# A change to a kernel

A Trainium2 kernel in Tile. Each change is traced through the code before it is run; then its result is given, and at the end why.

## The inputs

From the reference program:

~~~python
kernel_name = 'mk_decoder_preln_d1_seqx_r4_e81e9e'
~~~

The reference program's inputs, by name, type and shape:

~~~text
x: float32 [16, 256, 256]
ctx_1024: float32 [16, 256, 256]
L0_attn_W_qkv: float32 [16, 256, 48]
L0_attn_W_out: float32 [16, 16, 256]
L0_xattn_ifgate_w: float32 [16, 768]
L0_xattn_ifgate_b: float32 [16]
L0_xattn_outnorm_w: float32 [256]
L0_ffn_router_w: float32 [256, 8]
L0_ffn_router_b: float32 [8]
L0_ffn_expert_up: float32 [8, 1024, 256]
L0_ffn_expert_down: float32 [8, 256, 1024]
~~~

## The kernel

This version passes the check below. Parts that the changes do not touch are left out, as marked.

~~~python
import math
from contextlib import ExitStack
import numpy as np
import concourse.bass as bass
import concourse.tile as tile
from concourse import mybir
from concourse.bass_utils import run_bass_kernel_spmd
from concourse.masks import make_identity
from concourse._compat import with_exitstack
F32 = mybir.dt.float32
I32 = mybir.dt.int32
SP, PE, ACT = mybir.EngineType.SP, mybir.EngineType.PE, mybir.EngineType.Activation
AF = mybir.ActivationFunctionType
ALU = mybir.AluOpType
AX = mybir.AxisListType
PSUM = bass.MemoryType.PSUM
P = 128
B, S, D = 16, 256, 256
NA, HA = 16, 16
NQ = NA // 4
NX, HX = 8, 32
E, FF = 8, 1024
SC = S // P
DC = D // P
FC = FF // P
GB = 8
UB = 4
TB = 256
HP = 32
PB = 3
UT = UB * SC
EARLY = 2
SUB = TB // P
REGION = B * S
TOKENS = B * S
ROW = D + E + 1
def halves(u):
    return (2 * u * UB * S - E * (P - 1)) // P + 1
HALF = [halves(1)]
PAIR = [(halves(2) - HALF[0] - E) // 2]
PAIR.append((halves(3) - HALF[0] - 2 * PAIR[0] - E) // 2)
PAIR.append((halves(4) - HALF[0] - 2 * sum(PAIR) - E) // 2)
HALF.append((2 * TOKENS + E * (P - 1)) // P - HALF[0] - 2 * sum(PAIR))
FIRST = HALF[0]
SECOND = FIRST + PAIR[0]
THIRD = SECOND + PAIR[1]
NBLK = THIRD + PAIR[2] + HALF[1]
UPS = 3
AHEAD = 4
CAP = 15.0
LN_EPS = 1e-5
NORM_EPS = 1e-6
BACKEND_EPS = 5e-5
@with_exitstack
def decoder_layer(
    ctx: ExitStack,
    tc: tile.TileContext,
    x: bass.AP,
    cx: bass.AP,
    wqkv: bass.AP,
    wout: bass.AP,
    wgate: bass.AP,
    bgate: bass.AP,
    onorm: bass.AP,
    wrout: bass.AP,
    brout: bass.AP,
    wup: bass.AP,
    wdown: bass.AP,
    out: bass.AP,
):
    nc = tc.nc
    const = ctx.enter_context(tc.tile_pool(name="const", bufs=1))
    xpool = ctx.enter_context(tc.tile_pool(name="x", bufs=1))
    dram = ctx.enter_context(tc.tile_pool(name="dram", bufs=1, space=bass.MemoryType.DRAM))
    nc.scalar.preload_act_table_set("natural_log_exp_and_others")
    xs = []
    for g in range(B // GB):
        xg = xpool.tile([P, GB, SC, ROW], F32, tag=f"x{g}", name=f"x{g}")
        xs.append(xg)
    def load(b):
        nc.sync.dma_start(out=xs[b // GB][:, b % GB, :, :D], in_=x[b].rearrange("(c p) d -> p c d", p=P))
    def xtile(b, c):
        return xs[b // GB][:, b % GB, c, :D]
    ident = const.tile([P, P], F32, name="ident")
    make_identity(nc, ident)
    ones = const.tile([P, P], F32, name="ones")
    nc.gpsimd.memset(ones, 1.0)
    earlier = const.tile([P, P], F32, name="earlier")
    nc.gpsimd.affine_select(
        out=earlier, in_=ones, compare_op=ALU.is_ge, fill=0.0, base=-1, pattern=[[1, P]], channel_multiplier=-1
    )
    mask_a = const.tile([P, S], F32, name="mask_a")
    nc.gpsimd.memset(mask_a, 0.0)
    nc.gpsimd.affine_select(
        out=mask_a[:, P:], in_=mask_a[:, P:], compare_op=ALU.is_ge, fill=-1e10, base=0,
        pattern=[[-1, P]], channel_multiplier=1,
    )
    gain = const.tile([P, D], F32, name="gain")
    wrout_sb = const.tile([P, DC, E], F32, name="wrout_sb")
    brout_sb = const.tile([P, E], F32, name="brout_sb")
    def counted(shape, pattern, base, by_partition, name):
        i = const.tile(shape, I32, name=f"{name}_i")
        nc.gpsimd.iota(i, pattern=pattern, base=base, channel_multiplier=by_partition)
        f = const.tile(shape, F32, name=name)
        nc.gpsimd.tensor_copy(f, i)
        return f
    regions = counted([P, E], [[REGION, E]], 0, 0, "regions")
    numbers = counted([P, SUB, E], [[P, SUB], [0, E]], 0, 1, "numbers")
# ... lines 109 to 111 left out
    token = counted([P, B * SC], [[P, B * SC]], 0, 1, "token")
    for g in range(B // GB):
        nc.gpsimd.tensor_copy(
            xs[g][:, :, :, D + E].rearrange("p b c -> p (b c)"), token[:, g * GB * SC : (g + 1) * GB * SC]
        )
    table = dram.tile([E * REGION + TB, ROW], F32, tag="table", name="table")
    acc = dram.tile([TOKENS + TB, D], F32, tag="acc", name="acc")
    free = const.tile([P, E], F32, name="free")
    nc.vector.tensor_copy(free, regions)
    given = const.tile([P, E], F32, name="given")
    nc.vector.memset(given, 0.0)
    def statistics(b, mv, rstd):
        for c in range(SC):
            st = lstm.tile([P, 6], F32, tag="st", name="st", bufs=4)
            nc.vector.bn_stats(st, xtile(b, c))
            nc.vector.bn_aggr(mv[:, c, :], st)
        nc.vector.tensor_scalar(rstd, mv[:, :, 1], LN_EPS, None, ALU.add)
        nc.scalar.activation(rstd, rstd, AF.Ln)
        nc.scalar.activation(rstd, rstd, AF.Exp, scale=-0.5)
    def normalized(xn, b, mv, rstd, engine=nc.gpsimd):
        for c in range(SC):
            engine.tensor_scalar(
                xn[:, c, :], xtile(b, c), mv[:, c, 0:1], rstd[:, c : c + 1], ALU.subtract, ALU.mult
            )
    def transposed(pool, src):
        ps = pool.tile([P, DC, S], F32, tag="t", name="ps_t")
        for dc in range(DC):
            for c in range(SC):
                nc.tensor.transpose(ps[:, dc, c * P : (c + 1) * P], src(c, dc), ident)
        return ps
    mixers = ExitStack()
    lstm = mixers.enter_context(tc.tile_pool(name="lstm", bufs=2))
    ps_t = ctx.enter_context(tc.tile_pool(name="ps_t", bufs=2, space=PSUM))
    ps_s = ctx.enter_context(tc.tile_pool(name="ps_s", bufs=6, space=PSUM))
    attention = ExitStack()
    att = attention.enter_context(tc.tile_pool(name="att", bufs=2, side="right"))
    big = attention.enter_context(tc.tile_pool(name="big", bufs=1, side="right"))
    wqk_in = lstm.tile([P, DC, 2 * NA * HA], F32, tag="mb", name="wqk_in")
    wv_sb = big.tile([P, DC, NA * HA], F32, tag="wv_sb", name="wv_sb")
    wout_sb = lstm.tile([P, 2, D], F32, tag="xn", name="wout_sb", bufs=3)
# ... lines 152 to 156 left out
    for b in range(2, B):
        load(b)
    nc.sync.dma_start(out=gain, in_=onorm.partition_broadcast(P))
    nc.sync.dma_start(out=wrout_sb, in_=wrout.rearrange("(c p) e -> p c e", p=P))
    nc.sync.dma_start(out=brout_sb, in_=brout.partition_broadcast(P))
    wqk_sb = big.tile([P, DC, NA, 2, HA], F32, tag="wqk_sb", name="wqk_sb")
    for dc in range(DC):
        (nc.scalar.copy if dc == 0 else nc.vector.tensor_copy)(
            wqk_sb[:, dc].rearrange("p n j h -> p j n h"),
            wqk_in[:, dc].rearrange("p (j n h) -> p j n h", j=2, h=HA),
        )
    vs, ks, mxs = [], [], []
    extra = const.tile([P, 1], F32, name="extra")
    nc.vector.tensor_reduce(extra, ident.rearrange("p (g h) -> p g h", h=HP)[:, :, HA], AX.X, ALU.add)
    for i in range(2):
        v = big.tile([P, SC, NA, HP], F32, tag=f"v{i}", name=f"v{i}")
        nc.gpsimd.memset(v, 0.0)
        nc.gpsimd.memset(v[:, :, :, HA : HA + 1], 1.0)
        vs.append(v)
        kt = big.tile([P, NQ, S], F32, tag=f"kt{i}", name=f"kt{i}")
        nc.scalar.copy(kt.rearrange("p q s -> p (q s)"), extra.to_broadcast([P, NQ * S]))
        ks.append(kt)
    for i in range(2):
        m = big.tile([P, SC, 4, HP], F32, tag=f"mxs{i}", name=f"mxs{i}")
        nc.gpsimd.memset(m, 0.0)
        mxs.append(m)
    wq = const.tile([P, SC, NA], F32, name="wq")
    def output_sums():
        ps = ps_t.tile([P, D], F32, tag="t", name="ps_wsum")
        for c in range(2):
            nc.tensor.matmul(ps, lhsT=ones, rhs=wout_sb[:, c, :], start=c == 0, stop=c == 1)
        own = const.tile([P, P // NA], F32, name="own")
        nc.vector.tensor_reduce(own, ident.rearrange("p (i l) -> p i l", l=NA), AX.X, ALU.add)
        for c in range(SC):
            wsel = big.tile([P, NA, P // NA], F32, tag="wsel", name="wsel")
            nc.vector.tensor_tensor(
                wsel, ps.rearrange("p (n c i) -> p c n i", n=NA, c=SC)[:, c],
                own[:, None, :].to_broadcast([P, NA, P // NA]), ALU.mult,
            )
            nc.vector.tensor_reduce(wq[:, c, :], wsel, AX.X, ALU.add)
    def step(f, *args):
        return lambda: f(*args)
    seq, quads = {}, {}
    def start1(b):
        mv = lstm.tile([P, SC, 2], F32, tag="mv1", name="mv1")
        rstd = lstm.tile([P, SC], F32, tag="rstd1", name="rstd1")
        statistics(b, mv, rstd)
        xn = lstm.tile([P, SC, D], F32, tag="xn", name="xn", bufs=3)
        normalized(xn, b, mv, rstd, nc.gpsimd if b else nc.vector)
        seq[b] = {"xn": xn}
    def turn1(b):
        xn = seq[b]["xn"]
        ps = transposed(ps_t, lambda c, dc: xn[:, c, dc * P : (dc + 1) * P])
        xnt = att.tile([P, DC, S], F32, tag="xnt", name="xnt", bufs=1)
        nc.scalar.copy(xnt, ps)
        seq[b]["xnt"] = xnt
    def project(b, half):
        xnt = seq[b]["xnt"]
        if half == 0:
            seq[b]["qt"] = att.tile([P, NQ, S], F32, tag="qt", name="qt")
        ps = ps_t.tile([P, 2, S], F32, tag="t", name="ps_qk")
# ... lines 218 to 234 left out
    def project_v(b):
        xnt = seq[b]["xnt"]
        ps = ps_t.tile([P, SC, D], F32, tag="t", name="ps_v")
        for c in range(SC):
            for dc in range(DC):
                nc.tensor.matmul(
                    ps[:, c, :], lhsT=xnt[:, dc, c * P : (c + 1) * P], rhs=wv_sb[:, dc, :],
                    start=dc == 0, stop=dc == DC - 1,
                )
        nc.scalar.copy(vs[b % 2][:, :, :, :HA], ps.rearrange("p c (n h) -> p c n h", n=NA))
    def rows(h):
        return slice(HP * h, HP * h + HP)
    def diagonals(p):
        for block in (p[:, :, :P], p[:, :, S:]):
            nc.gpsimd.affine_select(
                out=block, in_=block, compare_op=ALU.is_ge, fill=0.0, base=0,
                pattern=[[0, 4], [1, P]], channel_multiplier=-1,
            )
    def maxima(k):
        b, quad = divmod(k, NQ)
        qt, kt = seq[b]["qt"], ks[b % 2]
        ps = [ps_s.tile([P, 3 * P], F32, tag="s", name="ps_s") for _ in range(4)]
# ... lines 257 to 264 left out
        for h in range(4):
            for c, part in ((1, slice(0, S)), (0, slice(S, 3 * P))):
                n = part.stop - part.start
                masked = att.tile([P, S], F32, tag="masked", name="masked", bufs=1)
# ... lines 269 to 273 left out
    def queries(k):
        b, quad = divmod(k, NQ)
        mx = mxs[k % 2]
        ps = ps_t.tile([P, S], F32, tag="t", name="ps_mx")
        for c in range(SC):
            nc.tensor.transpose(
                ps[:, c * P : (c + 1) * P], mx[:, c].rearrange("p n h -> p (n h)"), ident
            )
        qa = att.tile([P, S], F32, tag="qa", name="qa", bufs=2)
        nc.vector.tensor_tensor(qa, ps, seq[b]["qt"][:, quad, :], ALU.add)
        quads[k]["qa"] = qa
    def weights(k):
        b, quad = divmod(k, NQ)
        kt, qa = ks[b % 2], quads[k]["qa"]
        p = att.tile([P, 4, 3 * P], F32, tag="p", name="p", bufs=PB)
        quads[k]["p"] = p
        ps = [ps_s.tile([P, 3 * P], F32, tag="s", name="ps_st") for _ in range(4)]
# ... lines 291 to 301 left out
    def values(k):
        b, quad = divmod(k, NQ)
        p, v = quads[k]["p"], vs[b % 2]
        if quad == 0:
            seq[b]["avt"] = att.tile([P, NQ, S], F32, tag="avt", name="avt", bufs=1)
        pa = ps_t.tile([P, S], F32, tag="t", name="ps_av")
# ... lines 308 to 319 left out
    def by_token(b):
        avt = seq[b]["avt"]
        for c in range(SC):
            ps = ps_t.tile([P, NA, HP], F32, tag="t", name="ps_o")
            for quad in range(NQ):
                nc.tensor.transpose(
                    ps[:, 4 * quad : 4 * quad + 4, :].rearrange("p n h -> p (n h)"),
                    avt[:, quad, c * P : (c + 1) * P], ident,
                )
            rs = att.tile([P, NA], F32, tag="rs", name="rs")
            nc.vector.reciprocal(rs, ps[:, :, HA])
            nc.vector.tensor_tensor(rs, rs, wq[:, c, :], ALU.mult)
            nc.vector.tensor_tensor(
                avs[b // GB][:, c, :, b % GB, :].rearrange("p h n -> p n h"),
                ps[:, :, :HA], rs[:, :, None].to_broadcast([P, NA, HA]), ALU.mult,
            )
        del seq[b]
    def reorder(g):
        outs = {}
        def gather(c, h0):
            if h0 == 0:
                outs[c] = lstm.tile([P, P, HA], F32, tag="mb", name="o")
            ps = ps_s.tile([P, P, 4], F32, tag="s", name="ps_r")
            for h in range(4):
                nc.tensor.transpose(
                    ps[:, :, h], avs[g][:, c, h0 + h, :, :].rearrange("p b n -> p (b n)"), ident
                )
            nc.scalar.copy(outs[c][:, :, h0 : h0 + 4], ps)
        def spread(c, i0, sc):
            ps = ps_s.tile([P, 4, GB, NA], F32, tag="s", name="ps_x")
            for i in range(4):
                nc.tensor.transpose(
                    ps[:, i].rearrange("p b n -> p (b n)"),
                    outs[c][:, (i0 + i) * NA + sc * 8 :, :][:, :8, :].rearrange("p l h -> p (l h)"),
                    ident,
                )
            at = c * 8 + i0
            dst = xs[g][:, :, sc, :D].rearrange("p b (n i) -> p b n i", i=NA)[:, :, :, at : at + 4]
            nc.vector.tensor_tensor(dst, ps.rearrange("p i b n -> p b n i"), dst, ALU.add)
        gathers = [step(gather, c, h0) for c in range(SC) for h0 in range(0, HA, 4)]
        spreads = [step(spread, c, i0, sc) for c in range(SC) for i0 in (0, 4) for sc in range(SC)]
        return gathers, spreads
    wg = lstm.tile([P, 2 * DC, 2, HP], F32, tag="wg", name="wg", bufs=1)
    nc.gpsimd.memset(wg, 0.0)
    wg_in = lstm.tile([P, 3 * DC, 2 * NX], F32, tag="wg_in", name="wg_in", bufs=1)
    nc.sync.dma_start(out=wg_in, in_=wgate)
    nc.vector.tensor_add(wg_in[:, DC : 2 * DC, :], wg_in[:, DC : 2 * DC, :], wg_in[:, 2 * DC :, :])
    nc.vector.tensor_copy(
        wg[:, :, :, :NX], wg_in[:, : 2 * DC, :].rearrange("p k (i n) -> p k i n", i=2)
    )
    bg = lstm.tile([P, 2], F32, tag="bg", name="bg", bufs=1)
    nc.gpsimd.memset(bg, 0.0)
    for j in range(UB):
        nc.sync.dma_start(out=bg[HP * j : HP * j + NX, :], in_=bgate.rearrange("(i n) -> n i", i=2))
    nc.vector.tensor_scalar(bg, bg, 2.0 / CAP, None, ALU.mult)
    less_cap = lstm.tile([P, 1], F32, tag="less_cap", name="less_cap", bufs=1)
    nc.gpsimd.memset(less_cap, -CAP)
    sumcol = lstm.tile([P, HP], F32, tag="sumcol", name="sumcol", bufs=1)
    nc.gpsimd.memset(sumcol, 0.0)
    nc.gpsimd.memset(sumcol[:, :1], 1.0)
    mix, unit = {}, {}
    def load2(b):
        cin = lstm.tile([P, SC, D], F32, tag="cin", name="cin", bufs=UB + 2)
        nc.sync.dma_start(out=cin, in_=cx[b].rearrange("(c p) d -> p c d", p=P))
        mix.setdefault(b, {})["cin"] = cin
    def start2(b):
        mv = lstm.tile([P, SC, 2], F32, tag="mv2", name="mv2")
        rstd = lstm.tile([P, SC], F32, tag="rstd2", name="rstd2")
        statistics(b, mv, rstd)
        xn = lstm.tile([P, SC, D], F32, tag="xn", name="xn2", bufs=3)
        normalized(xn, b, mv, rstd)
        mix.setdefault(b, {})["xn"] = xn
    def turn2(b):
        m = mix[b]
        m["qt"] = lstm.tile([P, DC, S], F32, tag="qt2", name="qt2", bufs=UB + 1)
        m["ct"] = lstm.tile([P, DC, S], F32, tag="ct2", name="ct2", bufs=UB + 1)
        ps = transposed(ps_t, lambda c, dc: m["cin"][:, c, dc * P : (dc + 1) * P])
        nc.vector.tensor_copy(m["ct"], ps)
        ps = transposed(ps_t, lambda c, dc: m["xn"][:, c, dc * P : (dc + 1) * P])
        nc.scalar.copy(m["qt"], ps)
    def gates(u):
        pg = ps_t.tile([P, 2, S], F32, tag="t", name="ps_g")
        for i in range(2):
            for k in range(2 * DC):
                for j in range(UB):
                    m = mix[u * UB + j]
                    nc.tensor.matmul(
                        pg[rows(j), i, :], lhsT=wg[:, k, i, :], rhs=m["qt" if k < DC else "ct"][:, k % DC, :],
                        start=k == 0, stop=k == 2 * DC - 1, tile_position=(0, HP * j), skip_group_check=True,
                    )
        r = lstm.tile([P, 2, S], F32, tag="r", name="r", bufs=1)
        for i in range(2):
            nc.scalar.activation(r[:, i, :], pg[:, i, :], AF.Exp, bias=bg[:, i : i + 1], scale=2.0 / CAP)
        nc.vector.tensor_scalar(r, r, 1.0, None, ALU.add)
        nc.vector.reciprocal(r, r)
        nl = r[:, 1, :]
        nc.scalar.activation(nl, nl, AF.Exp, bias=less_cap[:, 0:1], scale=2.0 * CAP)
        nc.scalar.activation(nl, nl, AF.Ln, bias=1.0)
        cs = lstm.tile([P, S], F32, tag="cs", name="cs", bufs=1)
        nc.vector.tensor_tensor_scan(cs, ones[:, :1].to_broadcast([P, S]), nl, 0.0, ALU.mult, ALU.add)
        a = lstm.tile([P, S], F32, tag="a", name="a", bufs=1)
        nc.vector.scalar_tensor_tensor(a, r[:, 0, :], -2.0 * CAP, cs, ALU.mult, ALU.add)
        mm = lstm.tile([P, S], F32, tag="mm", name="mm", bufs=1)
        nc.vector.tensor_tensor_scan(mm, a, a, -3.0e38, ALU.max, ALU.max)
        unit[u] = a, cs, mm
    def gates_out(u):
        a, cs, mm = unit[u]
        scratch = dram.tile([UB, NX, S], F32, tag=f"mm{u}", name=f"mm{u}")
        for j in range(UB):
            nc.sync.dma_start(out=scratch[j], in_=mm[HP * j : HP * j + NX, :])
        nc.vector.tensor_tensor(cs, cs, mm, ALU.subtract)
        unit[u] = a, cs, scratch
    def gates_by_token(u):
        a, cs, scratch = unit[u]
        ps = ps_t.tile([P, 2, SC, P], F32, tag="t", name="ps_g2")
        for i, rowed in enumerate((a, cs)):
            for c in range(SC):
                nc.tensor.transpose(ps[:, i, c, :], rowed[:, c * P : (c + 1) * P], ident)
        at = lstm.tile([P, SC, UB, NX], F32, tag="at", name="at")
        em = lstm.tile([P, SC, UB, NX], F32, tag="em", name="em")
        ps = ps.rearrange("p i c (j h) -> p i c j h", h=HP)[:, :, :, :, :NX]
        nc.vector.tensor_copy(at, ps[:, 0])
        nc.scalar.activation(em, ps[:, 1], AF.Exp, bias=less_cap[:, 0:1])
        nc.vector.tensor_scalar(em, em, BACKEND_EPS, None, ALU.add)
        unit[u] = at, em, scratch
    def maxima2(b):
        mb = lstm.tile([P, NX, S], F32, tag="mb", name="mb")
        nc.sync.dma_start(out=mb, in_=unit[b // UB][2][b % UB].partition_broadcast(P))
        mix[b]["mb"] = mb
        mix[b]["d"], mix[b]["ht"] = {}, {}
    def decay(b, dc):
        at, mb = unit[b // UB][0], mix[b]["mb"]
        d = lstm.tile([P, 4, 3 * P], F32, tag="d", name="d", bufs=PB)
        for h in range(4):
            n = 4 * dc + h
            j = b % UB
            nc.scalar.activation(d[:, h, :S], mb[:, n, :], AF.Exp, bias=at[:, 0, j, n : n + 1], scale=-1.0)
            nc.scalar.activation(d[:, h, S:], mb[:, n, P:], AF.Exp, bias=at[:, 1, j, n : n + 1], scale=-1.0)
        diagonals(d)
        mix[b]["d"][dc] = d
    def scores2(b, dc):
        m, d = mix[b], mix[b]["d"][dc]
        ps = [ps_s.tile([P, 3 * P], F32, tag="s", name="ps_sc") for _ in range(4)]
        for h in range(4):
            nc.tensor.matmul(
                ps[h][:, :S], lhsT=m["ct"][rows(h), dc, :P], rhs=m["qt"][rows(h), dc, :], start=True, stop=True
            )
        for h in range(4):
            nc.tensor.matmul(
                ps[h][:, S:], lhsT=m["ct"][rows(h), dc, P:], rhs=m["qt"][rows(h), dc, P:],
                start=True, stop=True,
            )
        for h in range(4):
            nc.vector.scalar_tensor_tensor(
                d[:, h, :], ps[h], 1.0 / math.sqrt(HX), d[:, h, :], ALU.mult, ALU.mult
            )
    def values2(b, dc):
        m = mix[b]
        cin, d = m["cin"], m["d"].pop(dc)
        m["ht"][dc] = lstm.tile([P, 2, S], F32, tag="ht", name="ht", bufs=3)
        ps = ps_t.tile([P, 2, S], F32, tag="t", name="ps_h")
        for i in range(2):
            for c in range(SC):
                for h in range(4):
                    n = 4 * dc + h
                    nc.tensor.matmul(
                        ps[rows(h), i, c * P :],
                        lhsT=cin[:, c, n * HX : (n + 1) * HX] if i == 0 else sumcol,
                        rhs=d[:, h, :S] if c == 0 else d[:, h, S:],
                        start=c == 0, stop=c == SC - 1, tile_position=(0, HP * h), skip_group_check=True,
                    )
        nc.scalar.copy(m["ht"][dc], ps)
    def finish(b):
        m, ht = mix[b], mix[b]["ht"]
        em = unit[b // UB][1]
        pd = ps_t.tile([P, SC, DC, P], F32, tag="t", name="ps_d")
        ps = ps_t.tile([P, SC, DC, P], F32, tag="t", name="ps_hn")
        for i, out in ((1, pd), (0, ps)):
            for c in range(SC):
                for dc in range(DC):
                    nc.tensor.transpose(out[:, c, dc, :], ht[dc][:, i, c * P : (c + 1) * P], ident)
        total = pd.rearrange("p c d (h r) -> p c d h r", r=HP)[:, :, :, :, 0]
        shape = [P, SC, DC, 4]
        den = lstm.tile(shape, F32, tag="den", name="den")
        nc.scalar.activation(den, total, AF.Abs)
        nc.vector.scalar_tensor_tensor(
            den, den, BACKEND_EPS, em[:, :, b % UB, :].rearrange("p c (d h) -> p c d h", d=DC),
            ALU.add, ALU.max,
        )
        nc.vector.scalar_tensor_tensor(den, den, NORM_EPS, den, ALU.mult, ALU.mult)
        flat = ps.rearrange("p c d (h x) -> p (c d h) x", x=HX)
        sq = lstm.tile([P, SC * NX, HX], F32, tag="sq", name="sq", bufs=1)
        nc.scalar.activation(sq, flat, AF.Square)
        g = lstm.tile([P, SC * NX], F32, tag="g", name="g")
        nc.vector.tensor_reduce(g, sq, AX.X, ALU.add)
        nc.vector.scalar_tensor_tensor(
            g, g, 1.0 / HX, den.rearrange("p c d h -> p (c d h)"), ALU.mult, ALU.add
        )
        nc.scalar.activation(g, g, AF.Ln)
        nc.scalar.activation(g, g, AF.Exp, scale=-0.5)
        nc.vector.tensor_tensor(sq, flat, g[:, :, None].to_broadcast([P, SC * NX, HX]), ALU.mult)
        hn = sq.rearrange("p (c n) x -> p c (n x)", c=SC)
        nc.gpsimd.tensor_tensor(hn, hn, gain[:, None, :].to_broadcast([P, SC, D]), ALU.mult)
        dst = xs[b // GB][:, b % GB, :, :D]
        nc.gpsimd.tensor_tensor(dst, dst, hn, ALU.add)
        del mix[b]
    routed = {}
    sent, fetched, added = [], [], []
    def layer3(b):
        u, j = divmod(b, UB)
        if j == 0:
            routed[u] = {
                "mv": lstm.tile([P, UT, 2], F32, tag="mv3", name="mv3"),
                "rstd": lstm.tile([P, UT], F32, tag="rstd3", name="rstd3"),
                "logit": lstm.tile([P, UT, E], F32, tag="logit", name="logit", bufs=1),
            }
        r, part = routed[u], slice(SC * j, SC * j + SC)
        statistics(b, r["mv"][:, part], r["rstd"][:, part])
        i = nc.sync.dma_start(
            out=acc[b * S : (b + 1) * S].rearrange("(c p) d -> p c d", p=P), in_=xs[b // GB][:, b % GB, :, :D]
        )
        for other in added:
            tc.declare_no_dep(i.ins, other, reason="blocks given out before have none of these tokens")
    def scale3(b):
        u, j = divmod(b, UB)
        r = routed[u]
        for c in range(SC):
            i = SC * j + c
            nc.gpsimd.tensor_scalar(
                xtile(b, c), xtile(b, c), r["mv"][:, i, 0:1], r["rstd"][:, i : i + 1], ALU.subtract, ALU.mult
            )
    def turn3(b):
        ps = transposed(ps_t, lambda c, dc: xtile(b, c)[:, dc * P : (dc + 1) * P])
        xt = lstm.tile([P, DC, S], F32, tag="sq", name="xt3", bufs=1)
        nc.scalar.copy(xt, ps)
        routed[b // UB]["xt"] = xt
    def logits(b):
        u, j = divmod(b, UB)
        xt = routed[u]["xt"]
        if j == 0:
            routed[u]["rowed"] = lstm.tile([P, 2, S], F32, tag="r", name="rowed", bufs=1)
        ps = ps_t.tile([P, S], F32, tag="t", name="ps_l")
        part = slice(HP * j, HP * j + E)
        for dc in range(DC):
            nc.tensor.matmul(
                ps[part, :], lhsT=wrout_sb[:, dc, :], rhs=xt[:, dc, :], start=dc == 0, stop=dc == DC - 1,
                tile_position=(0, HP * j), skip_group_check=True,
            )
        nc.scalar.copy(routed[u]["rowed"][part, 0, :], ps[part, :])
    def logits_by_token(u):
        rowed, logit = routed[u]["rowed"], routed[u]["logit"]
        ps = ps_t.tile([P, SC, P], F32, tag="t", name="ps_lt")
        for c in range(SC):
            nc.tensor.transpose(ps[:, c, :], rowed[:, 0, c * P : (c + 1) * P], ident)
        for c in range(SC):
            nc.vector.tensor_tensor(
                logit.rearrange("p (j c) e -> p c j e", c=SC)[:, c],
                ps[:, c, :].rearrange("p (j r) -> p j r", r=HP)[:, :, :E],
                brout_sb[:, None, :].to_broadcast([P, UB, E]), ALU.add,
            )
    def by_tile(t):
        return t[:, :, None].to_broadcast([P, UT, E])
    def by_expert(t):
        return t[:, None, :].to_broadcast([P, UT, E])
    def small(tag, shape=(P, UT, E), bufs=1):
        return lstm.tile(list(shape), F32, tag=tag, name=tag, bufs=bufs)
    def softmax3(u):
        logit = routed[u]["logit"]
        red = small("red", (P, UT))
        nc.vector.tensor_reduce(red, logit, AX.X, ALU.max)
        nc.vector.tensor_tensor(logit, logit, by_tile(red), ALU.subtract)
        nc.scalar.activation(logit, logit, AF.Exp)
    def choose(u):
        logit = routed[u]["logit"]
        red = small("red", (P, UT))
        nc.vector.tensor_reduce(red, logit, AX.X, ALU.add)
        nc.vector.reciprocal(red, red)
        prob = small("prob")
        nc.vector.tensor_tensor(prob, logit, by_tile(red), ALU.mult)
        chosen = lstm.tile([P, 2, UT, E], F32, tag="chosen", name="chosen", bufs=1)
        left = prob
        for k in range(2):
            red = small("red", (P, UT))
            nc.vector.tensor_reduce(red, left, AX.X, ALU.max)
            largest = small("largest")
            nc.vector.tensor_tensor(largest, left, by_tile(red), ALU.is_equal)
            nc.vector.tensor_tensor(largest, largest, by_expert(falling), ALU.mult)
            red = small("red", (P, UT))
# ... lines 608 to 613 left out
        nc.vector.tensor_tensor(sel, chosen[:, 0], chosen[:, 1], ALU.add)
        g, t0 = divmod(u * UT, GB * SC)
        weight = xs[g].rearrange("p b c r -> p (b c) r")[:, t0 : t0 + UT, D : D + E]
        nc.vector.tensor_tensor(weight, sel, prob, ALU.mult)
# ... lines 618 to 620 left out
    def count(u):
        r = routed[u]
        ps = ps_t.tile([P, UT + 1, E], F32, tag="t", name="ps_n")
        for k in range(UT):
            nc.tensor.matmul(
                ps[:, k:UT, :].rearrange("p t e -> p (t e)"), lhsT=ones if k else earlier,
                rhs=r["sel"][:, : UT - k, :].rearrange("p t e -> p (t e)"), start=k == 0, stop=k == UT - 1,
                skip_group_check=True,
            )
        nc.tensor.matmul(ps[:, UT, :], lhsT=ones, rhs=r["number"], start=True, stop=True, skip_group_check=True)
        slot = small("slot")
        nc.vector.tensor_tensor(slot, ps[:, :UT, :], by_expert(free), ALU.add)
        nc.vector.tensor_tensor(free, free, ps[:, UT, :], ALU.add)
        mine = lstm.tile([P, 2, UT, E], F32, tag="mine", name="mine", bufs=1)
        nc.vector.tensor_tensor(mine, r["chosen"], slot[:, None].to_broadcast([P, 2, UT, E]), ALU.mult)
        placef = small("placef", (P, 2, UT))
        nc.vector.tensor_reduce(placef, mine, AX.X, ALU.add)
        place = lstm.tile([P, 2, UT], I32, tag="place", name="place")
        nc.vector.tensor_copy(place, placef)
        r["place"] = place
    def send(place, row):
        i = nc.gpsimd.indirect_dma_start(
            out=table, out_offset=bass.IndirectOffsetOnAxis(ap=place, axis=0), in_=row, in_offset=None,
            bounds_check=E * REGION - 1, oob_is_err=False,
        )
        for other in sent:
            tc.declare_no_dep(i.ins, other, reason="the slots of any two rows differ")
        for other in fetched:
            tc.declare_no_dep(i.ins, other, reason="blocks given out before have no slot that was still free")
        sent.append(i.ins)
    def send_unit(u, c0, c1):
        g, t0 = divmod(u * UT, GB * SC)
        source = xs[g].rearrange("p b c r -> p (b c) r")
        for i in range(c0, c1):
            for k in range(2):
                send(routed[u]["place"][:, k, i : i + 1], source[:, t0 + i, :])
    plans, blk = {}, {}
    def plan(pool, ids, size, last=False):
        n, name = len(ids), f"p{ids[0]}"
        k = size // P
        def tile_(tag, shape, own=False):
            return pool.tile(list(shape), F32, tag=f"{tag}{name if own else ''}", name=tag, bufs=1)
        def count_over(have, cnt, nt):
            over = tile_("over", (P, E, TOKENS // P))[:, :, :nt]
            nc.vector.tensor_tensor(
                over, cnt[:, :, None].to_broadcast([P, E, nt]),
                thresholds[:, None, :nt].to_broadcast([P, E, nt]), ALU.is_gt,
            )
            nc.vector.tensor_reduce(have, over, AX.X, ALU.add)
        cnt, have = tile_("cnt", (P, E)), tile_("have", (P, E))
        nc.vector.tensor_tensor(cnt, free, regions, ALU.subtract)
        if not last:
            nc.vector.tensor_scalar(cnt, cnt, 0.5 - P, None, ALU.add)
        count_over(have, cnt, TOKENS // P)
        nc.vector.tensor_tensor(have, have, given, ALU.subtract)
        if k > 1:
            nc.vector.tensor_scalar(cnt, have, 0.5 - k, float(P) / k, ALU.add, ALU.mult)
            count_over(have, cnt, TOKENS // size)
        end, begin = tile_("end", (P, E)), tile_("begin", (P, E))
        nc.vector.tensor_tensor_scan(end, ones[:, :1].to_broadcast([P, E]), have, 0.0, ALU.mult, ALU.add)
        nc.vector.tensor_tensor(begin, end, have, ALU.subtract)
        shape = [P, n, E]
        one, tmp = tile_("one", shape, True), tile_("tmp", shape, True)
        at = blocks[:, :n, None].to_broadcast(shape)
        nc.vector.tensor_tensor(one, at, begin[:, None, :].to_broadcast(shape), ALU.is_ge)
        nc.vector.tensor_tensor(tmp, at, end[:, None, :].to_broadcast(shape), ALU.is_lt)
        nc.vector.tensor_tensor(one, one, tmp, ALU.mult)
        origin = tile_("origin", (P, E))
        nc.vector.scalar_tensor_tensor(origin, begin, -float(k), given, ALU.mult, ALU.add)
        nc.vector.scalar_tensor_tensor(origin, origin, float(P), regions, ALU.mult, ALU.add)
        which = tile_("which", (P, 2, n), True)
        nc.vector.tensor_tensor(tmp, one, falling[:, None, :].to_broadcast(shape), ALU.mult)
        nc.vector.tensor_reduce(which[:, 0, :], tmp, AX.X, ALU.add)
        nc.vector.tensor_tensor(tmp, one, origin[:, None, :].to_broadcast(shape), ALU.mult)
        nc.vector.tensor_reduce(which[:, 1, :], tmp, AX.X, ALU.add)
        nc.vector.scalar_tensor_tensor(which[:, 1, :], blocks[:, :n], float(size), which[:, 1, :], ALU.mult, ALU.add)
        if last:
            used = tile_("used", (P, n))
            nc.vector.tensor_reduce(used, one, AX.X, ALU.add)
            nc.vector.tensor_scalar(which[:, 1, :], which[:, 1, :], -float(E * REGION), None, ALU.add)
            nc.vector.tensor_tensor(which[:, 1, :], which[:, 1, :], used, ALU.mult)
            nc.vector.tensor_scalar(which[:, 1, :], which[:, 1, :], float(E * REGION), None, ALU.add)
        nc.vector.tensor_scalar(which[:, 0, :], which[:, 0, :], -1.0, float(E), ALU.mult, ALU.add)
        nc.vector.tensor_scalar(which[:, 0, :], which[:, 0, :], float(E - 1), None, ALU.min)
        whichi = pool.tile([P, 2, n], I32, tag=f"whichi{name}", name="whichi", bufs=1)
        nc.vector.tensor_copy(whichi, which)
        if not last:
            nc.vector.tensor_scalar(end, end, float(n), None, ALU.min)
            nc.vector.tensor_scalar(begin, begin, float(n), None, ALU.min)
            nc.vector.tensor_tensor(end, end, begin, ALU.subtract)
            nc.vector.scalar_tensor_tensor(given, end, float(k), given, ALU.mult, ALU.add)
        for i, b in enumerate(ids):
            plans[b] = one[:, i : i + 1, :], whichi[:1, :, i : i + 1], len(sent)
            blk[b] = {"n": k}
    def mixing(group, slow):
        b0, b1 = group * GB, (group + 1) * GB
        ready = b0 + UB
        u = b0 // UB
        def pause(n):
            return [None] * (n if slow else 0)
        first = [step(load2, b) for b in range(b0, ready)] + [step(start2, b0)]
        for b in range(b0, ready):
            if b + 1 < ready:
                first.append(step(start2, b + 1))
            first.append(step(turn2, b))
        first += [step(gates, u), None, None] + pause(4) + [step(gates_out, u), step(gates_by_token, u), None]
        first += [step(maxima2, b0)] + pause(2)
        units = [[(b, dc) for b in range(v * UB, (v + 1) * UB) for dc in range(DC)] for v in (u, u + 1)]
        gap = [(None, None)] * (2 if slow else 0)
        halves = units[0] + gap + units[1]
        n, n0 = len(halves), len(units[0]) + len(gap)
        second = {
            0: [(load2, ready), (start2, ready)],
            1: [(load2, ready + 1), (turn2, ready), (start2, ready + 1)],
            2: [(turn2, ready + 1), (start2, ready + 2)],
            4: [(load2, ready + 2), (turn2, ready + 2), (start2, ready + 3)],
            5: [(load2, ready + 3)],
            6: [(turn2, ready + 3), (gates, u + 1)],
            n0 - 1: [(gates_out, u + 1), (gates_by_token, u + 1)],
        }
        end = [(4, finish), (2, values2)] if slow else [(2, values2), (3, finish)]
        lags = ((1, scores2), *end, (5, layer3), (7, scale3), (8, turn3), (9, logits))
        rest, outgoing, part = [], [], 0
        for i in range(n + 16):
            if i < n and halves[i][0] is not None:
                b, dc = halves[i]
                rest.append(step(decay, b, dc))
                if dc == DC - 1 and b + 1 < b1 and b + 1 != ready:
                    rest.append(step(maxima2, b + 1))
            for lag, f in lags:
                if not 0 <= i - lag < n or halves[i - lag][0] is None:
                    continue
                b, dc = halves[i - lag]
                if f in (scores2, values2):
                    rest.append(step(f, b, dc))
                elif dc == DC - 1:
                    rest.append(step(f, b))
                    if f is logits and (b + 1) % UB == 0:
                        v = b // UB
                        rest += pause(1) + [step(logits_by_token, v), step(softmax3, v)] + pause(1)
                        rest += [step(choose, v)] + pause(2) + [step(count, v)] + pause(1)
                        outgoing = [step(send_unit, v, c, c + 1) for c in range(UT)]
            for _ in range(min(2, len(outgoing))):
                rest.append(outgoing.pop(0))
                if not outgoing:
                    rest += [step(f, *args) for f, *args in plans_of[v]]
                    part = part or len(rest)
            rest += [step(*x) for x in second.get(i, [])]
            if i == n0 - 1:
                rest.append(step(maxima2, ready))
        return first, rest[:part], rest[part:]
    avs = {}
    def attend_next(k):
        b, quad = divmod(k, NQ)
        if k < B * NQ:
            maxima(k)
        if b + 1 < B:
            if quad == 0:
                turn1(b + 1)
            elif quad < NQ - 1:
                project(b + 1, quad - 1)
        if 0 <= k - 1 < B * NQ:
            queries(k - 1)
        if 0 <= k - 2 < B * NQ:
            weights(k - 2)
        if 0 <= k - 4 < B * NQ:
            done, part = divmod(k - 4, NQ)
            if done % GB == 0 and part == 0:
                avs[done // GB] = big.tile([P, SC, HA, GB, NA], F32, tag="av", name="av")
            values(k - 4)
        if b + 1 < B and quad == NQ - 1:
            project_v(b + 1)
        if 0 <= k - 4 < B * NQ and part == NQ - 1:
            by_token(done)
        if quad == NQ - 2 and b + 2 < B:
            start1(b + 2)
    for b in range(2):
        start1(b)
    turn1(0)
    for i in range(2):
        project(0, i)
    project_v(0)
    output_sums()
    nc.vector.tensor_scalar(gain, gain, 1.0, None, ALU.add)
    k0 = GB * NQ + 4
    last = B * NQ + 4
    def take(steps):
        f = steps.pop(0)
        if f is not None:
            f()
    def take_evenly(steps, done, total):
        while steps and (all_steps - len(steps)) * total < all_steps * done:
            take(steps)
# ... lines 814 to 839 left out
    moe = ctx.enter_context(tc.tile_pool(name="moe", bufs=2, side="right", reuse_waits="tile"))
    unused = []
    def make_pads():
        pad = moe.tile([P, SUB, ROW], F32, tag="pad", name="pad", bufs=1)
        unused.append(pad)
        nc.gpsimd.memset(pad, 0.0)
        nc.vector.tensor_scalar(pad[:, :, D + E], numbers[:, :, 0], float(TOKENS), None, ALU.add)
        i = nc.sync.dma_start(out=acc[TOKENS:].rearrange("(c p) d -> p c d", p=P), in_=pad[:, :, :D])
        for other in added:
            tc.declare_no_dep(i.ins, other, reason="full blocks have no unused slots")
        i = nc.sync.dma_start(out=table[E * REGION :].rearrange("(c p) d -> p c d", p=P), in_=pad)
        for other in sent + fetched:
            tc.declare_no_dep(i.ins, other, reason="these rows are behind all regions")
    def send_pads():
        ends = moe.tile([P, E], F32, tag="ends", name="ends", bufs=1)
        nc.vector.tensor_scalar(ends, regions, float(REGION), None, ALU.add)
        padf = moe.tile([P, E], F32, tag="padf", name="padf", bufs=1)
        nc.vector.tensor_tensor(padf, numbers[:, 0, :], free, ALU.add)
        beyond = moe.tile([P, E], F32, tag="beyond", name="beyond", bufs=1)
        nc.vector.tensor_tensor(beyond, padf, ends, ALU.is_ge)
        nc.vector.scalar_tensor_tensor(padf, beyond, 1e6, padf, ALU.mult, ALU.add)
        padi = moe.tile([P, E], I32, tag="padi", name="padi", bufs=1)
        nc.vector.tensor_copy(padi, padf)
        for e in range(E):
            send(padi[:, e : e + 1], unused[0][:, 0, :])
    def load_rows(i):
        n = blk[i]["n"]
        s = nc.values_load(plans[i][1][:, 1], engines=[SP], min_val=0, max_val=E * REGION)
        r = moe.tile([P, SUB, ROW], F32, tag="rows", name="rows")
        f = nc.sync.dma_start(out=r[:, :n], in_=table[bass.ds(s, n * P)].rearrange("(c p) d -> p c d", p=P))
        for other in sent[plans[i][2] :]:
            tc.declare_no_dep(f.ins, other, reason="the block's slots were taken when it was given out")
        fetched.append(f.ins)
        blk[i]["r"] = r
    def load_up(i):
        e = nc.values_load(plans[i][1][:, 0], engines=[SP], min_val=0, max_val=E - 1)
        pool = late[0] if i >= THIRD else moe
        up = pool.tile([P, DC, FF], F32, tag="up", name="up", bufs=UPS if pool is moe else AHEAD + 1)
        nc.sync.dma_start(out=up, in_=wup[bass.ds(e, 1)].rearrange("o p c f -> p (o c) f"))
        blk[i].update(up=up, e=e)
    def load_down(i):
        pool = late[0] if i >= THIRD else moe
        down = pool.tile([P, FC, D], F32, tag="down", name="down")
        nc.sync.dma_start(out=down, in_=wdown[bass.ds(blk[i]["e"], 1)].rearrange("o p c d -> p (o c) d"))
        blk[i]["down"] = down
    def turn_block(i):
        m = blk[i]
        n, r = m["n"], m["r"]
        ps = ps_t.tile([P, DC, n * P], F32, tag="t", name="ps_r")
# ... lines 889 to 891 left out
        xt = moe.tile([P, DC, TB], F32, tag="xt", name="xt")
        nc.vector.tensor_copy(xt[:, :, : n * P], ps)
        w = moe.tile([P, SUB, E], F32, tag="w", name="w", bufs=1)
        nc.vector.tensor_tensor(w[:, :n], r[:, :n, D : D + E], plans[i][0].to_broadcast([P, n, E]), ALU.mult)
        wt = moe.tile([P, SUB], F32, tag="wt", name="wt", bufs=6)
        nc.vector.tensor_reduce(wt[:, :n], w[:, :n], AX.X, ALU.add)
        to = moe.tile([P, SUB], I32, tag="to", name="to", bufs=6)
        nc.vector.tensor_copy(to[:, :n], r[:, :n, D + E])
        h = moe.tile([P, FC * TB], F32, tag="h", name="h")
        m.update(xt=xt, wt=wt, to=to, h=h[:, : FC * n * P].rearrange("p (f t) -> p f t", f=FC))
    def up_part(i, part, direct):
# ... lines 903 to 905 left out
        ps = ps_s.tile([P, k, t], F32, tag="s", name="ps_u")
# ... lines 907 to 914 left out
        if direct:
            nc.scalar.activation(h, ps, AF.Gelu)
        else:
            nc.vector.tensor_copy(h, ps)
    def gelu_block(i):
        h = blk[i]["h"].rearrange("p f t -> p (f t)")
        nc.scalar.activation(h, h, AF.Gelu)
    def down_part(i, c):
        m = blk[i]
        ps = ps_s.tile([P, D], F32, tag="s", name="ps_d")
# ... lines 925 to 928 left out
        y = moe.tile([P, D], F32, tag="y", name="y", bufs=4)
        nc.vector.tensor_scalar(y, ps, m["wt"][:, c : c + 1], None, ALU.mult)
        a = nc.gpsimd.indirect_dma_start(
            out=acc, out_offset=bass.IndirectOffsetOnAxis(ap=m["to"][:, c : c + 1], axis=0),
            in_=y, in_offset=None, bounds_check=TOKENS + TB - 1, oob_is_err=True, compute_op=ALU.add,
# ... lines 934 to 937 left out
    def make_room():
        mixers.close()
        late.append(ctx.enter_context(tc.tile_pool(name="late", bufs=AHEAD + 1, reuse_waits="tile")))
# ... lines 941 to 947 left out
    def size(i0, i1):
        return sum(1 if i < FIRST else 2 for i in range(i0, i1))
    with tc.manual_schedule(engines={PE, ACT, SP}):
        for i in range(2):
# ... lines 952 to 997 left out
):
# ... lines 999 to 1018 left out
    args = [
        nc.dram_tensor(k, v.shape, mybir.dt.from_np(v.dtype), kind="ExternalInput").ap() for k, v in arrays.items()
    ]
    args.append(nc.dram_tensor("out_x", (B, S, D), F32, kind="ExternalOutput").ap())
    with tile.TileContext(nc) as tc:
        decoder_layer(tc, *args)
    r = run_bass_kernel_spmd(nc, [arrays], core_ids=[0])
    return r.results[0]["out_x"]
~~~

## The check

Each version is built for the chip and then run in the instruction-level simulator with its race detector on. The run must end, and the outputs must be finite and agree with the reference within bounds. A version can fail by a data race, a semaphore race, a deadlock, NaN or inf, wrong values, a read of memory that it has not written, or a refusal by the build. The simulator fills memory that was never written with NaN and refuses most reads of bytes that still belong to an earlier tile. Tile gives a tile its slot at its first write; tiles of one tag take their slots in the order in which the code first writes them, while other ready work may be reordered; a deadlock over slots is found when the kernel is built.

## Change 1, to the kernel above

~~~diff
--- before.py
+++ after.py
@@ -45,6 +45,7 @@
 SECOND = FIRST + PAIR[0]
 THIRD = SECOND + PAIR[1]
 NBLK = THIRD + PAIR[2] + HALF[1]
+GAP = 10
 UPS = 3
 AHEAD = 4
 CAP = 15.0
@@ -382,12 +383,14 @@
         cin = lstm.tile([P, SC, D], F32, tag="cin", name="cin", bufs=UB + 2)
         nc.sync.dma_start(out=cin, in_=cx[b].rearrange("(c p) d -> p c d", p=P))
         mix.setdefault(b, {})["cin"] = cin
+    def quick(b):
+        return nc.vector if b >= GB else nc.gpsimd
     def start2(b):
         mv = lstm.tile([P, SC, 2], F32, tag="mv2", name="mv2")
         rstd = lstm.tile([P, SC], F32, tag="rstd2", name="rstd2")
         statistics(b, mv, rstd)
         xn = lstm.tile([P, SC, D], F32, tag="xn", name="xn2", bufs=3)
-        normalized(xn, b, mv, rstd)
+        normalized(xn, b, mv, rstd, quick(b))
         mix.setdefault(b, {})["xn"] = xn
     def turn2(b):
         m = mix[b]
@@ -519,9 +522,9 @@
         nc.scalar.activation(g, g, AF.Exp, scale=-0.5)
         nc.vector.tensor_tensor(sq, flat, g[:, :, None].to_broadcast([P, SC * NX, HX]), ALU.mult)
         hn = sq.rearrange("p (c n) x -> p c (n x)", c=SC)
-        nc.gpsimd.tensor_tensor(hn, hn, gain[:, None, :].to_broadcast([P, SC, D]), ALU.mult)
+        quick(b).tensor_tensor(hn, hn, gain[:, None, :].to_broadcast([P, SC, D]), ALU.mult)
         dst = xs[b // GB][:, b % GB, :, :D]
-        nc.gpsimd.tensor_tensor(dst, dst, hn, ALU.add)
+        quick(b).tensor_tensor(dst, dst, hn, ALU.add)
         del mix[b]
     routed = {}
     sent, fetched, added = [], [], []
@@ -545,7 +548,7 @@
         r = routed[u]
         for c in range(SC):
             i = SC * j + c
-            nc.gpsimd.tensor_scalar(
+            quick(b).tensor_scalar(
                 xtile(b, c), xtile(b, c), r["mv"][:, i, 0:1], r["rstd"][:, i : i + 1], ALU.subtract, ALU.mult
             )
     def turn3(b):
@@ -726,7 +729,7 @@
         first += [step(gates, u), None, None] + pause(4) + [step(gates_out, u), step(gates_by_token, u), None]
         first += [step(maxima2, b0)] + pause(2)
         units = [[(b, dc) for b in range(v * UB, (v + 1) * UB) for dc in range(DC)] for v in (u, u + 1)]
-        gap = [(None, None)] * (2 if slow else 0)
+        gap = [(None, None)] * (GAP if slow else 0)
         halves = units[0] + gap + units[1]
         n, n0 = len(halves), len(units[0]) + len(gap)
         second = {
@@ -736,8 +739,21 @@
             4: [(load2, ready + 2), (turn2, ready + 2), (start2, ready + 3)],
             5: [(load2, ready + 3)],
             6: [(turn2, ready + 3), (gates, u + 1)],
-            n0 - 1: [(gates_out, u + 1), (gates_by_token, u + 1)],
         }
+        if slow:
+            second = {
+                0: [(load2, ready)],
+                1: [(load2, ready + 1)],
+                4: [(load2, ready + 2)],
+                6: [(load2, ready + 3)],
+                8: [(start2, ready)],
+                9: [(turn2, ready), (start2, ready + 1)],
+                10: [(turn2, ready + 1), (start2, ready + 2)],
+                11: [(turn2, ready + 2), (start2, ready + 3)],
+                12: [(turn2, ready + 3)],
+                14: [(gates, u + 1)],
+            }
+        second[n0 - 1] = [(gates_out, u + 1), (gates_by_token, u + 1)]
         end = [(4, finish), (2, values2)] if slow else [(2, values2), (3, finish)]
         lags = ((1, scores2), *end, (5, layer3), (7, scale3), (8, turn3), (9, logits))
         rest, outgoing, part = [], [], 0
~~~

### Trace

1. The hunks, in order.
   - A constant `GAP = 10`.
   - A helper `quick(b)`, giving `nc.vector` for b >= 8 and `nc.gpsimd` otherwise.
   - `start2` passes that engine to `normalized` (tag `xn`, bufs 3).
   - `finish` uses it for the two `tensor_tensor` calls on `hn` (tag `sq`) and on `dst` in `xs`.
   - `scale3` uses it for the in-place `tensor_scalar` on `xtile`.
   - In `mixing`, the slow gap goes from 2 to `GAP` empty halves.
   - For slow groups, `second` is rebuilt with later times for `load2`, `start2`, `turn2` and `gates`. The `n0 - 1` entry is now added after it. Tags touched include `cin`, `xn`, `qt2`, `ct2`, `r`, `cs`, `a`, `mm`, plus `t` in PSUM.

2. `quick` and its users. It is defined in `decoder_layer` before any step runs, and `GB` and `nc` exist. All operands are SBUF float32: `xn`, `xtile`, `mv`, `rstd`, `sq`, `gain`, `xs`. Each tile starts at partition 0, so the two tensor inputs of `hn * gain` and `dst + hn` start in one quadrant; the Trainium skill's warning on two SBUF inputs in different quadrants does not apply. `tensor_tensor` and `tensor_scalar` with [P, 1] scalars are already used on the Vector engine. `normalized` has an `engine` parameter. Cross-engine and same-engine dependences on `sq`, `xs` and `xn` are tracked by access. These hunks add no illegal operand.

3. The new timeline for a slow group. `halves` has 8 + 10 + 8 = 26 entries, so n = 26, n0 = 18. Halves 0..7 are b0..b0+3 with dc 0 and 1; 8..17 are empty; 18..25 are the second unit. For sequence b0+k the dc = 1 half is 2k+1. With the slow lags that gives:
   - `values2` at 2k+3
   - `finish` at 2k+5
   - `layer3` at 2k+6
   - `scale3` at 2k+8
   - `turn3` at 2k+9
   - `logits` at 2k+10

   So `logits` runs at i = 10, 12, 14, 16, and `logits_by_token`, `softmax3`, `choose`, `count` follow at 16. Sends go at 16 to 19, two each.

4. `cin`, bufs 6. `first` loads four. `load2(ready)` at 0 and `load2(ready + 1)` at 1 take slots five and six. `load2(ready + 2)` at 4 needs b0's slot; its last reader is `values2(b0, 1)` at i = 3. `load2(ready + 3)` at 6 needs b0+1's, last read at 5. Every reader precedes the writer in code order, so the sync queue has nothing circular to wait for.

5. `qt2` and `ct2`, bufs 5. `first` writes four. `turn2` calls fall at 9, 10, 11 and 12. The fifth tile has a free slot; the sixth, at 10, needs b0's, last read in `scores2(b0, 1)` at i = 2. The eighth, at 12, needs b0+2's, read at 6. `gates(u + 1)` at 14 comes after all four tiles are written.

6. `xn`, bufs 3: `start2` at 8, 9, 10, 11, each read by `turn2` one iteration later, so at most two are live. The order within 9 is `turn2(ready)` and then `start2(ready + 1)`, so each read has its producer ahead. Tag `sq`, bufs 1, alternates `finish` and `xt3`. At i = 9, `finish(b0+2)` comes before `turn3(b0)`; `logits(b0)` at 10 reads that `xt3`; the next `finish` is at 11. The alternation holds.

7. Tag `r`, bufs 1. Two functions use it. `gates` has
   `r = lstm.tile([P, 2, S], F32, tag="r", name="r", bufs=1)`
   and `logits` has
   `routed[u]["rowed"] = lstm.tile([P, 2, S], F32, tag="r", name="rowed", bufs=1)` when j == 0.
   Question: does `gates(u + 1)` fall inside the life of `rowed`? Before the change it stood at i = 6, ahead of `logits(b0)` at 10, so its r was finished first. Now the line is `14: [(gates, u + 1)],`.

8. By hand.
   - i = 10: `logits(b0)` makes `rowed`; its first write is `nc.scalar.copy(routed[u]["rowed"][part, 0, :], ps[part, :])`, rows 0..7.
   - i = 12: `logits(b0+1)` writes rows 32..39.
   - i = 14: `logits(b0+2)` writes rows 64..71; then, because `second` follows the lags, `gates(u + 1)` runs. Its first write to the new `r` is `nc.scalar.activation(r[:, i, :], pg[:, i, :], AF.Exp, ...)`.
   - i = 16: `logits(b0+3)` writes rows 96..103 of the same `rowed`; `logits_by_token(u)` then transposes it.

   The single slot belongs to `rowed` until those transposes have read it.

9. Can the scheduler move the later copy ahead? The gate activation and the copy of `logits(b0+3)` are both on the scalar engine. The run is under `with tc.manual_schedule(engines={PE, ACT, SP}):`, so the scalar order is the code's order: the gate Exp before the copy at i = 16. The Exp waits for the slot, whose release waits for `logits_by_token`, which reads what the copy writes, and the copy stands behind the Exp. That is a cycle. Both tiles come from the same `lstm` pool with bufs 1, so no second slot breaks it.

10. Does some group take the slow branch? The calls to `mixing` are in left-out lines. The parameter exists, the passing code branches on it, and the change is made for it. The times do not depend on `group`: for b0 = 0 or b0 = 8 they are the same. If no call passed a true `slow` it would vanish, and then most of the diff would be inert.

11. The remaining places. `second[n0 - 1]` is key 17 when slow; no other key collides, and `gates_out` follows `gates` at 14. `maxima2(ready)` at 17 precedes `decay` at 18. When not slow, n0 = 8 and key 7 is as before. `part` is set at i = 19, with `plans_of[v]` for the first unit; how the callers consume it is left out. The second unit's logits start at 28, after its gates.

12. Forecast. The engine moves and the other tags hold. The certain fault on the fixed scalar order is the slot cycle on tag `r`: `gates(u + 1)` at 14 asks for the one slot while `rowed` lives from 10 to 16. The build should find this as a deadlock over slots, before any value is computed.

Verdict before the run: it deadlocks (chance of passing: 4 in 100).

### Result

The version deadlocked.

~~~text
DeadlockException: Deadlock detected!
Tile down_8898 (needed by I-8899, InstDMACopy from kernel.py::899) is waiting for a slot of tag 'down' (without tag= or offset=, a tile's tag is its name) of pool 'moe' (bufs=2); all of that tag's slots are held by down_8518, down_8714.
Tile r_8796 (needed by I-8797, InstActivation from kernel.py::415) is waiting for a slot of tag 'r' (without tag= or offset=, a tile's tag is its name) of pool 'lstm' (bufs=1); all of that tag's slots are held by rowed_8554.
If the tiles on a line above must be live at the same time, raise bufs= for their tag or give some of them another tag.
  line 1039, in kernel: with tile.TileContext(nc) as tc:
~~~

## Trying a fix

Step 9 found this: r_8796 is the gate tile whose Exp wants the only `r` slot of `lstm`, held by rowed_8554. The waiting down_8898 is likely a consequence, its holders' consumers queued behind that Exp. The `14: [(gates, u + 1)]` entry must move behind `logits_by_token`.

~~~diff
--- before.py
+++ after.py
@@ -752,5 +752,5 @@
                 11: [(turn2, ready + 2), (start2, ready + 3)],
                 12: [(turn2, ready + 3)],
-                14: [(gates, u + 1)],
+                16: [(gates, u + 1)],
             }
         second[n0 - 1] = [(gates_out, u + 1), (gates_by_token, u + 1)]
~~~

At 16 the lag steps append `logits(b0+3)` and `logits_by_token(u)` before `second`, so rowed's last readers precede the gate Exp on every fixed queue. `gates_out` and `gates_by_token` still follow at 17, and the next rowed comes at 28. No tile or byte is added. The remaining risks are that the `down` wait has its own cause in the left-out interleaving, or that the engine moves hide a race; both look small. Chance of passing: 86 in 100.

The patched version passed the check.

The run confirms that moving `gates(u + 1)` to 16 removes the cycle, and that the `down` wait had no separate cause; it is a simulator run, not one on a chip. The patch cures the fault and keeps `GAP = 10`, the engine moves and the other new times. It gives up the early place of those gates: in the code's order they now stand behind the last `logits`, `choose` and `count` of the first unit. A separate tag for `rowed` would be another place to mend, at a cost in SBUF that no run tested. That the holders' consumers stood behind the Exp rested on left-out lines.

## Why change 1 failed

The deciding rule is that a tile asking for the one slot of its tag may not stand, on an engine whose order is fixed, ahead of work that the holder's release needs. It follows from `bufs=1` on both `r` tiles and from ACT in `tc.manual_schedule(engines={PE, ACT, SP})`. Before the change, `gates` at 6 preceded the first `logits` at 10, so the two lives did not meet.

On a chip. The build stops while the instructions are being ordered, so no program exists and nothing reaches a chip.

The trace in hindsight. Steps 7 to 9 decided it, and they hold. The result settles the doubt of step 10, which rested on left-out calls to `mixing`: some group does take the slow branch, since in a fast group `gates` at 6 still precedes the first `logits` at 10. Step 9 took the scalar order from the printed `manual_schedule` line, whose body is partly left out; the message agrees with it but does not print the copy. The trace did not foresee the `down` line, which went away in the patched version with the cycle on `r`. No second fault showed.

To carry over. When a step is moved in a hand-ordered schedule, list every tile that shares its tag and check, trip by trip, whether its first write comes while other tiles hold all the slots of the tag. That is a deadlock where work that the release of those slots needs stands behind the write, directly or through other waits, on an engine whose order is fixed.
